# A change to a kernel

A Trainium2 kernel in raw Bass. Each change is traced through the code before it is run; then its result is given, and at the end why.

## The inputs

From the reference program:

~~~python
kernel_name = 'mk_xattn_seq_d1_seqx_r2_da25b8'
~~~

The reference program's inputs, by name, type and shape:

~~~text
x: float32 [4, 2048, 512]
ctx_1024: float32 [4, 77, 512]
mask_BxSxS2_bk1: bool [4, 2048, 77]
L0_xattn_wq: float32 [512, 512]
L0_xattn_wk: float32 [512, 512]
L0_xattn_wv: float32 [512, 512]
L0_xattn_wo: float32 [512, 512]
L0_xattn_gamma: float32 [512]
L0_xattn_beta: float32 [512]
~~~

## The kernel

This version passes the check below. Lines that stand in the diff are not repeated here, as marked.

~~~python
import numpy as np
import concourse.bass as bass
from concourse import mybir
from contextlib import ExitStack
P = 128
NB, LQ, D, H, HD, LK = 4, 2048, 512, 16, 32, 77
KT = D // P
T = NB * LQ // P
NBLK = T // 4
TB = LQ // P
# ... lines 11 to 25 stand in the diff
    x_v = x.rearrange("(t p) d -> t p d", p=P)
    out_v = out.rearrange("(t p) d -> t p d", p=P)
    def w_v(w):
        return w.rearrange("(k p) n -> p k n", p=P)
    ctx = ExitStack()
    with ctx:
        def sb(name, shape, dt=f32):
            return ctx.enter_context(nc.sbuf_tensor(name, shape, dt))
        def sem(name):
            return ctx.enter_context(nc.semaphore(name))
        wqh = sb("wqh", [P, KT, D], f32r)
        wql = sb("wql", [P, KT, D], f32r)
        woh = sb("woh", [P, KT, D], f32r)
# ... lines 39 to 47 stand in the diff
        bet = sb("bet", [P, D])
        ident = sb("ident", [P, P])
        mhalf = sb("mhalf", [P, 1])
# ... lines 51 to 61 stand in the diff
        rs = sb("rs", [P, 2, 3])
        ql0 = sb("ql0", [P, NG, D], f32r)
        ql1 = sb("ql1", [P, NG, D], f32r)
        wv_sb = sb("wv_sb", [P, KT, D])
        with ExitStack() as start:
            def early(name, shape):
                return start.enter_context(nc.sbuf_tensor(name, shape, f32))
            wk_sb = early("wk_sb", [P, KT, D])
# ... lines 70 to 87 stand in the diff
        d_y = [sem(f"d_y{i}") for i in range(YS)]
        p_k, p_v, p_q, p_s, p_tp, p_pv, p_o = (
# ... lines 90 to 104 stand in the diff
        def misc_free(pe, use):
            n = place[use] - 2
            if n < 0:
                return
# ... lines 109 to 114 stand in the diff
            for k in range(KT):
                sp.dma_start(ctx_sb[:, k, :], ctxT[:, k, :]).then_inc(d_k[k], 16)
                sp.dma_start(wk_sb[:, k, :], w_v(wk)[:, k, :]).then_inc(d_k[k], 16)
            def load_slice(n):
                if n >= NX:
                    sp.wait_ge(g_xl, n - NX + 1)
                sp.dma_start(xraw[:, n % NX, :], xT[n // KT, :, n % KT, :]).then_inc(d_xt[n % NX], 16)
            def load_res(t):
                if t >= XR:
                    sp.wait_ge(v_res, t - XR + 1)
# ... lines 125 to 137 stand in the diff
            for t in range(XR):
                load_res(t)
# ... lines 140 to 161 stand in the diff
        def _(pe):
            for k in range(KT):
                pe.wait_ge(d_k[k], 32)
                for g in range(NG):
                    mm = nc.tensor.matmul(bank[g][:, 0:NB * LK], wk_sb[:, k, g * P:(g + 1) * P], ctx_sb[:, k, :],
                                          start=(k == 0), stop=(k == KT - 1))
                    if k == KT - 1:
                        mm.then_inc(p_k, 1)
            def project_v(b):
                if b == 0:
                    pe.wait_ge(d_wv, 16)
                if b >= 2:
                    pe.wait_ge(a_v, b - 1)
                for k in range(KT):
                    last = nc.tensor.matmul(AVB[b % 2][0:LK, :], ctx_sb[:, k, b * LK:(b + 1) * LK], wv_sb[:, k, :],
                                            start=(k == 0), stop=(k == KT - 1))
                last.then_inc(p_v, 1)
            def project_q(i):
                blk, m = i // 4, i % 4
                misc_free(pe, ("q", i))
                if i >= 4:
                    pe.wait_ge(g_xl, 4 * (blk + 1))
                o = misc_bank(("q", i))
                n = 0
                for k in range(KT):
                    if i == 0:
                        pe.wait_ge(v_w, k + 1)
                        pe.wait_ge(g_xl, k + 1)
                    for w, s in ((wqh, xh), (wqh, xl), (wql, xh)):
                        last = nc.tensor.matmul(o[:], w[:, k, m * P:(m + 1) * P], s[:, blk % 2, k, :],
                                                start=(n == 0), stop=(n == 3 * KT - 1))
                        n += 1
                last.then_inc(p_q, 1)
            def scores(t, groups):
                blk, r = t // 4, t % 4
                for g in groups:
                    i = NG * t + g
                    if t == 0:
                        pe.wait_ge(v_k, 4 * g + 4)
                    pe.wait_ge(v_ql, 4 * blk + g + 1)
                    if i >= 2:
                        pe.wait_ge(v_st, i - 1)
                    o = SB[i % 2][:, 0:GW]
                    for n, (w, s) in enumerate(((qh, kh), (qh, kl), (ql, kh))):
                        last = nc.tensor.matmul(o, w[blk % 2][:, g, r * P:(r + 1) * P], s[:, g, t // TB, :],
# ... lines 207 to 242 stand in the diff
                        n += 1
# ... lines 244 to 275 stand in the diff
                return nc.scalar.activation(dst, src, ACT.Copy)
            def keep_x(n):
                act.wait_ge(d_xt[n % NX], 16 * (n // NX + 1))
                if n // KT >= 2:
                    act.wait_ge(p_q, 4 * (n // KT - 1))
                keep(xh[:, n // KT % 2, n % KT, :], xraw[:, n % NX, :]).then_inc(a_xh, 1)
            def keep_q(i):
                blk, m = i // 4, i % 4
                act.wait_ge(p_q, i + 1)
                if i == 4:
                    act.wait_ge(v_w, KT)
# ... lines 287 to 320 stand in the diff
                keep_x(k)
            act.wait_ge(v_z, 1)
            keep_k(0)
            keep_k(1)
            keep_q(0)
            keep_k(2)
            keep_q(1)
            keep_k(3)
            keep_x(4)
            keep_q(2)
            for n in range(5, 8):
                keep_x(n)
# ... lines 333 to 360 stand in the diff
            def low_k(g):
# ... lines 362 to 379 stand in the diff
                nc.vector.tensor_tensor(poison[:, ts], pf[:, 1], pf[:, 1], ALU.subtract).then_inc(v_ps, 1)
            def low_q(i):
                blk, m = i // 4, i % 4
                dve.wait_ge(a_qh, i + 1)
# ... lines 384 to 414 stand in the diff
                nc.vector.tensor_tensor(z[:, t % 2], misc_bank(("o", t))[:], xres[:, t % XR, :],
                                        ALU.add).then_inc(v_res, 1)
                dve.wait_ge(v_res, t + 1)
                nc.vector.bn_stats(st[:, t % 2], z[:, t % 2]).then_inc(v_bs, 1)
                dve.wait_ge(v_bs, t + 1)
                nc.vector.bn_aggr(mv[:, t % 2], st[:, t % 2]).then_inc(v_bn, 1)
            def standardise(o):
                w = o % YS
                dve.wait_ge(g_c, 3 * o + 3)
                if o >= YS:
# ... lines 425 to 437 stand in the diff
                                        ALU.subtract).then_inc(v_w, 1)
            dve.wait_ge(g_z, 1)
            low_k(0)
            low_k(1)
            low_q(0)
            low_k(2)
            low_q(1)
# ... lines 445 to 478 stand in the diff
            nc.gpsimd.memset(mhalf[:], -0.5)
            nc.gpsimd.memset(ident[:], 0.0).then_inc(g_id, 1)
# ... lines 481 to 486 stand in the diff
                    pool.wait_ge(p_q, 4 * (n // KT - 1))
                nc.gpsimd.tensor_tensor(xl[:, n // KT % 2, n % KT, :], xraw[:, n % NX, :],
# ... lines 489 to 499 stand in the diff
                pool.wait_ge(v_bn, o + 1)
                nc.gpsimd.tensor_scalar(rs[:, e, 0:1], mv[:, e, 1:2], EPS, poison[:, o:o + 1], ALU.add,
                                        ALU.add).then_inc(g_c, 1)
                nc.gpsimd.tensor_scalar(rs[:, e, 2:3], mv[:, e, 0:1], -1.0, 1.0, ALU.mult,
                                        ALU.mult).then_inc(g_c, 1)
                pool.wait_ge(g_c, 3 * o + 1)
                nc.gpsimd.tensor_tensor(rs[:, e, 1:2], rs[:, e, 0:1], mhalf[:], ALU.pow).then_inc(g_c, 1)
            def gain_and_shift(o):
                w = o % YS
                pool.wait_ge(v_ap, o + 1)
                nc.gpsimd.tensor_tensor(y[:, w], y[:, w], gam[:], ALU.mult).then_inc(g_ap, 1)
                pool.wait_ge(g_ap, o + 1)
# ... lines 512 to 530 stand in the diff
    from concourse.bass_utils import run_bass_kernel_spmd
    nc = bacc.Bacc("TRN2", target_bir_lowering=False, num_devices=1, dynamic_dma_scratch_size=1024)
    c = np.ascontiguousarray
    x2 = np.asarray(x).reshape(NB * LQ, D)
    arrays = {
        "x": c(x2),
# ... lines 537 to 543 stand in the diff
    out = nc.dram_tensor("out", [NB * LQ, D], mybir.dt.float32, kind="ExternalOutput").ap()
    cross_attention_layernorm(nc, *args, out)
    r = run_bass_kernel_spmd(nc, [arrays], core_ids=[0])
    return r.results[0]["out"].reshape(NB, LQ, D)
~~~

## The check

Each version is built for the chip and then run in the instruction-level simulator with its race detector on. The run must end, and the outputs must be finite and agree with the reference within bounds. A version can fail by a data race, a semaphore race, a deadlock, NaN or inf, wrong values, a read of memory that it has not written, or a refusal by the build. The simulator fills memory that was never written with NaN and refuses most reads of bytes that still belong to an earlier tile.

## Change 1, to the kernel above

~~~diff
--- before.py
+++ after.py
@@ -11,15 +11,24 @@
 GW = 4 * LK
 NG = 4
 HH = H // 2
-U = T // 2
+KM = 64
+KR = 16
 SCALE = float(np.float32(1.0) / np.sqrt(np.float32(HD)))
 EPS = 1e-5
 MASKED = -3.0e38
 XR = 2
-NX = 4
+NX = 3
 YS = 2
+STEPS = [(t, 4, half) for t in range(0, T - 4, 4) for half in range(2)]
+STEPS += [(t, 2, half) for t in (T - 4, T - 2) for half in range(2)]
+STEP_OF = {(t + r, half): e for e, (t, n, half) in enumerate(STEPS) for r in range(n)}
+E = len(STEPS)
+OUTPUTS = {t: (t - 5,) for t in range(5, T - 3)}
+OUTPUTS.update({T - 3: (T - 8, T - 7), T - 2: (T - 6, T - 5), T - 1: (T - 4,), T: (T - 3,), T + 1: (T - 2, T - 1)})
+def outputs(t):
+    return OUTPUTS.get(t, ())
 def cross_attention_layernorm(nc, x, xT, ctxT, mask, wq, wk, wv, wo, gamma, beta, out):
-    f32, f32r, bf16, u8 = mybir.dt.float32, mybir.dt.float32r, mybir.dt.bfloat16, mybir.dt.uint8
+    f32, f32r, u8 = mybir.dt.float32, mybir.dt.float32r, mybir.dt.uint8
     ALU = mybir.AluOpType
     ACT = mybir.ActivationFunctionType
     AX = mybir.AxisListType
@@ -39,9 +48,9 @@
         wol = sb("wol", [P, KT, D], f32r)
         kh = sb("kh", [P, NG, NB, GW], f32r)
         kl = sb("kl", [P, NG, NB, GW], f32r)
-        vs = sb("vs", [LK, NB, D])
-        msk = sb("msk", [P, 2, TB * LK], u8)
-        mb = sb("mb", [P, 2, TB, LK], bf16)
+        vm = sb("vm", [P, NB, 2, 4, HD])
+        vr = sb("vr", [P, NB, 2, 4, HD])
+        msk = sb("msk", [P, 2, TB, LK], u8)
         poison = sb("poison", [P, T])
         pf = sb("pf", [P, 2, TB])
         gam = sb("gam", [P, D])
@@ -51,11 +60,12 @@
         xraw = sb("xraw", [P, NX, D])
         xh = sb("xh", [P, 2, KT, D], f32r)
         xl = sb("xl", [P, 2, KT, D], f32r)
-        pr = sb("pr", [P, 2, H, LK])
+        pr = sb("pr", [P, H, LK])
+        pn = sb("pn", [P, 2, 5, P])
         nm = sb("nm", [P, 2, H])
         sm = sb("sm", [P, 2, H])
         rec = sb("rec", [P, 2, H])
-        ptr = sb("ptr", [LK, H, 2 * P])
+        ptr = sb("ptr", [P, 2, 5, D])
         xres = sb("xres", [P, XR, D])
         st = sb("st", [P, 2, 6])
         mv = sb("mv", [P, 2, 2])
@@ -70,18 +80,20 @@
             wq_raw = early("wq_raw", [P, KT, D])
             wo_raw = early("wo_raw", [P, KT, D])
             ctx_sb = early("ctx_sb", [P, KT, NB * LK])
+            vs = early("vs", [P, NB, 2, 4, 2, HD])
         qh0 = sb("qh0", [P, NG, D], f32r)
         qh1 = sb("qh1", [P, NG, D], f32r)
         z = sb("z", [P, 2, D])
         y = sb("y", [P, YS, D])
-        ah = sb("ah", [P, NG, 2 * P], f32r)
-        al = sb("al", [P, NG, 2 * P], f32r)
+        ah = sb("ah", [P, NG, D], f32r)
+        al = sb("al", [P, NG, D], f32r)
         qh, ql = (qh0, qh1), (ql0, ql1)
         bank = [ctx.enter_context(nc.psum_tensor(f"bank{i}", [P, 512], f32)) for i in range(8)]
         SB, PTB, AVB, MB = bank[0:2], bank[2:4], bank[4:6], bank[6:8]
         d_k = [sem(f"d_k{k}") for k in range(KT)]
         d_wq = [sem(f"d_wq{k}") for k in range(KT)]
         d_wv, d_wo = (sem(n) for n in ("d_wv", "d_wo"))
+        d_vm = [sem(f"d_vm{i}") for i in range(2)]
         d_msk, d_gb = [sem(f"d_msk{i}") for i in range(2)], sem("d_gb")
         d_xt = [sem(f"d_xt{i}") for i in range(NX)]
         d_xr = [sem(f"d_xr{i}") for i in range(XR)]
@@ -90,15 +102,15 @@
             sem(n) for n in ("p_k", "p_v", "p_q", "p_s", "p_tp", "p_pv", "p_o"))
         a_w, a_k, a_v, a_xh, a_qh, a_pt, a_exp, a_ah = (
             sem(n) for n in ("a_w", "a_k", "a_v", "a_xh", "a_qh", "a_pt", "a_exp", "a_ah"))
-        v_z, v_w, v_k, v_mb, v_pf, v_ps, v_ql, v_st, v_max, v_sum, v_rec, v_al, v_res, v_bs, v_bn, v_ap, v_y = (
-            sem(n) for n in ("v_z", "v_w", "v_k", "v_mb", "v_pf", "v_ps", "v_ql", "v_st", "v_max", "v_sum", "v_rec",
+        v_z, v_w, v_k, v_pf, v_ps, v_ql, v_st, v_max, v_sum, v_rec, v_al, v_res, v_bs, v_bn, v_ap, v_y = (
+            sem(n) for n in ("v_z", "v_w", "v_k", "v_pf", "v_ps", "v_ql", "v_st", "v_max", "v_sum", "v_rec",
                              "v_al", "v_res", "v_bs", "v_bn", "v_ap", "v_y"))
-        g_z, g_id, g_xl, g_norm, g_c, g_ap, g_y = (
-            sem(n) for n in ("g_z", "g_id", "g_xl", "g_norm", "g_c", "g_ap", "g_y"))
+        g_z, g_vz, g_id, g_xl, g_norm, g_c, g_ap, g_y = (
+            sem(n) for n in ("g_z", "g_vz", "g_id", "g_xl", "g_norm", "g_c", "g_ap", "g_y"))
         misc = [("q", i) for i in range(4)]
-        for t in range(T + 3):
+        for t in range(T + 2):
+            misc += [("o", o) for o in outputs(t)]
             misc += [("q", t + 4)] if t + 4 < T else []
-            misc += [("o", t - 3)] if t >= 3 else []
         place = {use: n for n, use in enumerate(misc)}
         def misc_bank(use):
             return MB[place[use] % 2]
@@ -109,6 +121,11 @@
             kind, i = misc[n]
             reader = {"q": v_ql, "o": v_res}[kind]
             pe.wait_ge(reader, i + 1)
+        def av_bank(e, gi):
+            return (SB if e == E - 1 else AVB)[gi]
+        def columns(e):
+            t, n, _ = STEPS[e]
+            return slice((t % 4) * P, (t % 4 + n) * P)
         block = ctx.enter_context(nc.Block())
         @block.sync
         def _(sp):
@@ -125,13 +142,24 @@
                 sp.dma_start(xres[:, t % XR], x_v[t]).then_inc(d_xr[t % XR], 16)
             def load_mask(b):
                 if b >= 2:
+                    sp.wait_ge(v_st, NG * TB * (b - 1))
                     sp.wait_ge(v_ps, b - 1)
-                sp.dma_start(msk[:, b % 2], mask[:, b * TB * LK:(b + 1) * TB * LK]).then_inc(d_msk[b % 2], 16)
-            load_mask(0)
+                sp.dma_start(msk[:, b % 2].rearrange("p t k -> p (t k)"),
+                             mask[:, b * TB * LK:(b + 1) * TB * LK]).then_inc(d_msk[b % 2], 16)
+            def place_v(b0, b1, done):
+                bs = slice(b0, b1)
+                for e in range(2):
+                    sp.dma_start(vm[KM * e:KM * e + KM, bs].rearrange("p b h s d -> p (b h s) d"),
+                                 vs[0:KM, bs, :, :, e, :].rearrange("p b h s d -> p (b h s) d")).then_inc(done, 16)
+                    for s in range(4):
+                        row = KM * e + KR * s
+                        sp.dma_start(vr[row + KM + KR - LK:row + KR, bs, :, s, :].rearrange("p b h d -> p (b h) d"),
+                                     vs[KM:LK, bs, :, s, e, :].rearrange("p b h d -> p (b h) d")).then_inc(done, 16)
             for k in range(KT):
                 sp.dma_start(wq_raw[:, k, :], w_v(wq)[:, k, :]).then_inc(d_wq[k], 16)
                 load_slice(k)
             sp.dma_start(wv_sb[:], w_v(wv)).then_inc(d_wv, 16)
+            load_mask(0)
             for n in range(4, 8):
                 load_slice(n)
             sp.dma_start(wo_raw[:], w_v(wo)).then_inc(d_wo, 16)
@@ -140,22 +168,29 @@
             sp.dma_start(gam[:], gamma.partition_broadcast(P)).then_inc(d_gb, 16)
             sp.dma_start(bet[:], beta.partition_broadcast(P)).then_inc(d_gb, 16)
             load_mask(1)
-            for n in range(8, 11):
+            for n in range(8, 10):
                 load_slice(n)
-            for t in range(T + 5):
-                if t + 11 < 4 * NBLK:
-                    load_slice(t + 11)
-                if t in (TB, 2 * TB):
+            for t in range(T + 3):
+                if t + 10 < 4 * NBLK:
+                    load_slice(t + 10)
+                if t == 1:
+                    sp.wait_ge(g_vz, 1)
+                    sp.wait_ge(a_v, 1)
+                    place_v(0, 1, d_vm[0])
+                if t == 3:
+                    sp.wait_ge(a_v, NB)
+                    place_v(1, NB, d_vm[1])
+                if t in (TB + 1, 2 * TB + 1):
                     load_mask(t // TB + 1)
-                if 4 <= t and t - 4 + XR < T:
-                    load_res(t - 4 + XR)
-                if t >= 5:
-                    o = t - 5
+                for o in outputs(t - 1):
                     if o < T - 2:
                         sp.wait_ge(g_y, o + 1)
                     else:
                         sp.wait_ge(v_y, 2 * (o - T + 3))
                     sp.dma_start(out_v[o], y[:, o % YS]).then_inc(d_y[o % YS], 16)
+                for o in outputs(t):
+                    if o + XR < T:
+                        load_res(o + XR)
             for i in range(YS):
                 sp.wait_ge(d_y[i], 16 * len(range(i, T, YS)))
         @block.tensor
@@ -207,36 +242,44 @@
                                                 start=(n == 0), stop=(n == 2))
                     last.then_inc(p_s, 1)
             def transpose_p(t, half):
-                pe.wait_ge(g_norm, 2 * t + half + 1)
-                for G in (2 * half, 2 * half + 1):
-                    i = 4 * t + G
-                    if i >= 2:
-                        pe.wait_ge(a_pt, i - 1)
+                n = 2 * t + half
+                pe.wait_ge(g_norm, n + 1)
+                if n >= 1:
+                    pe.wait_ge(a_pt, n)
+                for s in range(4):
+                    last = nc.tensor.transpose(PTB[0][:, s * P:(s + 1) * P], pn[:, half, s, :], ident[:])
+                last.then_inc(p_tp, 1)
+                nc.tensor.transpose(PTB[1][:, 0:P], pn[:, half, 4, :], ident[:]).then_inc(p_tp, 1)
+            def weigh_v(e):
+                t, n, half = STEPS[e]
+                b, cols = t // TB, columns(e)
+                if e == 0:
+                    pe.wait_ge(d_vm[0], 160)
+                if t == TB and half == 0:
+                    pe.wait_ge(d_vm[1], 160)
+                pe.wait_ge(a_pt, 2 * (t + n - 1) + half + 1)
+                if e == 0:
+                    pe.wait_ge(a_v, NB)
+                elif e < E - 1:
+                    pe.wait_ge(v_al, 2 * e)
+                else:
+                    pe.wait_ge(v_st, NG * T)
+                for v, first in ((vm, True), (vr, False)):
                     for j in range(4):
-                        last = nc.tensor.transpose(PTB[i % 2][0:LK, j * P:(j + 1) * P], pr[:, t % 2, 4 * G + j, :],
-                                                   ident[:])
-                    last.then_inc(p_tp, 1)
-            def weigh_v(u):
-                b = 2 * u // TB
-                for p in range(2):
-                    pe.wait_ge(a_pt, 8 * u + 4 + 2 * p + 2)
-                    if u >= 1:
-                        pe.wait_ge(v_al, 2 * (u - 1) + p + 1)
-                    for g in (2 * p, 2 * p + 1):
-                        for j in range(4):
-                            h = 4 * g + j
-                            last = nc.tensor.matmul(
-                                AVB[p][HD * j:HD * (j + 1), (g % 2) * 2 * P:(g % 2 + 1) * 2 * P],
-                                vs[:, b, h * HD:(h + 1) * HD], ptr[:, h, :], start=True, stop=True)
-                    last.then_inc(p_pv, 1)
+                        for gi in range(2):
+                            rows = slice(KM * gi, KM * gi + KM)
+                            c = j if first else 4
+                            mm = nc.tensor.matmul(av_bank(e, gi)[HD * j:HD * (j + 1), 0:n * P], v[rows, b, half, j, :],
+                                                  ptr[rows, half, c, cols], start=first, stop=not first)
+                            if not first and j == 3:
+                                mm.then_inc(p_pv, 1)
             def project_o(t):
-                u, r = t // 2, t % 2
+                r = t % 4
                 misc_free(pe, ("o", t))
                 o = misc_bank(("o", t))
                 n = 0
                 for k in range(KT):
-                    if k % 2 == 0:
-                        pe.wait_ge(v_al, 2 * u + k // 2 + 1)
+                    pe.wait_ge(v_al, 2 * STEP_OF[t, k // 2] + k % 2 + 1)
                     for w, s in ((ah, woh), (ah, wol), (al, woh)):
                         last = nc.tensor.matmul(o[:], w[:, k, r * P:(r + 1) * P], s[:, k, :],
                                                 start=(n == 0), stop=(n == 3 * KT - 1))
@@ -244,32 +287,66 @@
                 last.then_inc(p_o, 1)
             for i in range(4):
                 project_q(i)
-            for t in range(T + 3):
-                if t < T:
-                    scores(t, (0, 1))
+            for t in range(T - 4):
+                scores(t, (0, 1))
+                if t == 0:
+                    project_v(0)
                 if t == 1:
                     pe.wait_ge(g_id, 2)
-                if 1 <= t <= T:
+                if t >= 1:
                     transpose_p(t - 1, 0)
-                if t == 0:
-                    project_v(0)
-                if t + 4 < T:
-                    project_q(t + 4)
-                if t < T:
-                    scores(t, (2, 3))
+                for o in outputs(t):
+                    if o == 0:
+                        pe.wait_ge(a_w, KT + 1)
+                        pe.wait_ge(v_w, KT + 1)
+                    project_o(o)
+                if t % 4 == 0 and t >= 4:
+                    weigh_v(STEP_OF[t - 4, 0])
+                scores(t, (2, 3))
                 if t < 3:
                     project_v(t + 1)
-                if 1 <= t <= T:
+                if t >= 1:
                     transpose_p(t - 1, 1)
-                if t == 3:
-                    pe.wait_ge(a_w, KT + 1)
-                    pe.wait_ge(v_w, KT + 1)
-                if t >= 3:
-                    project_o(t - 3)
-                if 2 <= t <= T and t % 2 == 0:
-                    if t == 2:
-                        pe.wait_ge(a_v, NB)
-                    weigh_v(t // 2 - 1)
+                project_q(t + 4)
+                if t % 4 == 0 and t >= 4:
+                    weigh_v(STEP_OF[t - 4, 1])
+            t = T - 4
+            scores(t, (0, 1))
+            transpose_p(t - 1, 0)
+            project_o(t - 5)
+            weigh_v(E - 6)
+            scores(t, (2, 3))
+            transpose_p(t - 1, 1)
+            t = T - 3
+            scores(t, (0, 1))
+            transpose_p(t - 1, 0)
+            weigh_v(E - 5)
+            scores(t, (2, 3))
+            transpose_p(t - 1, 1)
+            project_o(T - 8)
+            project_o(T - 7)
+            t = T - 2
+            scores(t, (0, 1))
+            transpose_p(t - 1, 0)
+            project_o(T - 6)
+            project_o(T - 5)
+            scores(t, (2, 3))
+            transpose_p(t - 1, 1)
+            weigh_v(E - 4)
+            t = T - 1
+            scores(t, (0, 1))
+            transpose_p(t - 1, 0)
+            weigh_v(E - 3)
+            scores(t, (2, 3))
+            transpose_p(t - 1, 1)
+            project_o(T - 4)
+            transpose_p(t, 0)
+            project_o(T - 3)
+            transpose_p(t, 1)
+            weigh_v(E - 2)
+            weigh_v(E - 1)
+            project_o(T - 2)
+            project_o(T - 1)
         @block.scalar
         def _(act):
             def keep(dst, src):
@@ -287,34 +364,38 @@
                 if blk >= 2:
                     act.wait_ge(p_s, 4 * NG * (blk - 1))
                 keep(qh[blk % 2][:, m, :], misc_bank(("q", i))[:]).then_inc(a_qh, 1)
-            def keep_pt(t, G):
-                i = 4 * t + G
-                u = t // 2
-                act.wait_ge(p_tp, i + 1)
-                if u >= 1:
-                    act.wait_ge(p_pv, 2 * (u - 1) + G // 2 + 1)
-                keep(ptr[:, 4 * G:4 * G + 4, (t % 2) * P:(t % 2 + 1) * P],
-                     PTB[i % 2][0:LK, :].rearrange("p (h q) -> p h q", h=4)).then_inc(a_pt, 1)
+            def keep_pt(t, half):
+                n = 2 * t + half
+                cols = slice((t % 4) * P, (t % 4 + 1) * P)
+                act.wait_ge(p_tp, 2 * n + 1)
+                if t >= 4:
+                    act.wait_ge(p_pv, 2 * STEP_OF[t // 4 * 4 - 4, half] + 2)
+                keep(ptr[:, half, 0:4, cols], PTB[0][:].rearrange("p (c q) -> p c q", c=4))
+                act.wait_ge(p_tp, 2 * n + 2)
+                keep(ptr[:, half, 4, cols], PTB[1][:, 0:P]).then_inc(a_pt, 1)
             def exps(t, half):
                 act.wait_ge(v_max, 2 * t + half + 1)
                 for h in range(HH * half, HH * half + HH):
-                    s = pr[:, t % 2, h, :]
+                    s = pr[:, h, :]
                     last = nc.scalar.activation(s, s, ACT.Exp, bias=nm[:, t % 2, h:h + 1], scale=1.0)
                 last.then_inc(a_exp, 1)
-            def keep_a(u, p):
-                act.wait_ge(p_pv, 2 * u + p + 1)
-                if u >= 1:
-                    act.wait_ge(p_o, 2 * u)
-                keep(ah[:, 2 * p:2 * p + 2, :], AVB[p][:].rearrange("p (g q) -> p g q", g=2)).then_inc(a_ah, 1)
+            def keep_a(e):
+                t, n, half = STEPS[e]
+                for gi in range(2):
+                    act.wait_ge(p_pv, 2 * e + gi + 1)
+                    if t >= 4:
+                        act.wait_ge(p_o, t // 4 * 4)
+                    keep(ah[:, 2 * half + gi, columns(e)], av_bank(e, gi)[:, 0:n * P]).then_inc(a_ah, 1)
             def keep_k(g):
                 act.wait_ge(p_k, g + 1)
                 for j in range(4):
                     rows = slice(32 * j, 32 * j + 32)
-                    keep(kh[rows, g, :, j * LK:(j + 1) * LK],
-                         bank[g][rows, 0:NB * LK].rearrange("p (b k) -> p b k", b=NB)).then_inc(a_k, 1)
+                    nc.scalar.activation(kh[rows, g, :, j * LK:(j + 1) * LK],
+                                         bank[g][rows, 0:NB * LK].rearrange("p (b k) -> p b k", b=NB), ACT.Copy,
+                                         scale=SCALE).then_inc(a_k, 1)
             def keep_v(b):
                 act.wait_ge(p_v, b + 1)
-                keep(vs[:, b], AVB[b % 2][0:LK, :]).then_inc(a_v, 1)
+                keep(vs[0:LK, b].rearrange("p h s e d -> p (h s e d)"), AVB[b % 2][0:LK, :]).then_inc(a_v, 1)
             for k in range(KT):
                 act.wait_ge(d_wq[k], 16)
                 keep(wqh[:, k, :], wq_raw[:, k, :]).then_inc(a_w, 1)
@@ -333,28 +414,35 @@
             keep_q(3)
             act.wait_ge(d_wo, 16)
             keep(woh[:], wo_raw[:]).then_inc(a_w, 1)
-            for t in range(T + 3):
-                if t >= 3 and t % 2 == 1:
-                    keep_a((t - 3) // 2, 0)
-                    keep_a((t - 3) // 2, 1)
-                if 1 <= t <= T:
+            for t in range(T + 1):
+                if 1 <= t < T - 3:
+                    keep_q(t + 3)
+                if t % 4 == 1 and 5 <= t < T - 3:
+                    keep_a(STEP_OF[t - 5, 1])
+                if t == T - 1:
+                    keep_a(E - 4)
+                if t >= 1:
                     keep_pt(t - 1, 0)
-                    keep_pt(t - 1, 1)
+                if t == T - 3:
+                    keep_a(E - 5)
+                if t == T - 1:
+                    keep_a(E - 3)
+                if t + 8 < 4 * NBLK:
+                    keep_x(t + 8)
                 if t < T:
                     exps(t, 0)
-                if t == 0:
-                    keep_v(0)
-                if t + 4 < T:
-                    keep_q(t + 4)
-                if t + 8 < 4 * NBLK:
-                    keep_x(t + 8)
-                if 1 <= t <= T:
-                    keep_pt(t - 1, 2)
-                    keep_pt(t - 1, 3)
+                if t < 3:
+                    keep_v(t)
+                if t % 4 == 0 and 4 <= t < T:
+                    keep_a(STEP_OF[t - 4, 0])
+                if t >= 1:
+                    keep_pt(t - 1, 1)
+                if t == 2:
+                    keep_v(3)
                 if t < T:
                     exps(t, 1)
-                if t < 3:
-                    keep_v(t + 1)
+            keep_a(E - 2)
+            keep_a(E - 1)
         @block.vector
         def _(dve):
             nc.vector.memset(kh[:].bitcast(f32), 0.0).then_inc(v_z, 1)
@@ -362,18 +450,14 @@
                 for j in range(4):
                     rows = slice(32 * j, 32 * j + 32)
                     dve.wait_ge(a_k, 4 * g + j + 1)
-                    nc.vector.tensor_tensor(kl[rows, g, :, j * LK:(j + 1) * LK],
-                                            bank[g][rows, 0:NB * LK].rearrange("p (b k) -> p b k", b=NB),
-                                            kh[rows, g, :, j * LK:(j + 1) * LK].bitcast(f32),
-                                            ALU.subtract).then_inc(v_k, 1)
-            def mask_bias(b):
-                dve.wait_ge(d_msk[b % 2], 16 * (b // 2 + 1))
-                nc.vector.tensor_scalar(mb[:, b % 2].rearrange("p t k -> p (t k)"), msk[:, b % 2],
-                                        MASKED, None, ALU.mult).then_inc(v_mb, 1)
+                    nc.vector.scalar_tensor_tensor(
+                        out=kl[rows, g, :, j * LK:(j + 1) * LK],
+                        in0=bank[g][rows, 0:NB * LK].rearrange("p (b k) -> p b k", b=NB), scalar=SCALE,
+                        in1=kh[rows, g, :, j * LK:(j + 1) * LK].bitcast(f32), op0=ALU.mult,
+                        op1=ALU.subtract).then_inc(v_k, 1)
             def mask_all(b):
                 ts = slice(b * TB, (b + 1) * TB)
-                nc.vector.tensor_reduce(pf[:, 0], msk[:, b % 2].rearrange("p (t k) -> p t k", k=LK), AX.X,
-                                        ALU.min).then_inc(v_pf, 1)
+                nc.vector.tensor_reduce(pf[:, 0], msk[:, b % 2], AX.X, ALU.min).then_inc(v_pf, 1)
                 dve.wait_ge(v_pf, 2 * b + 1)
                 nc.vector.tensor_scalar(pf[:, 1], pf[:, 0], MASKED, 10.0, ALU.mult, ALU.mult).then_inc(v_pf, 1)
                 dve.wait_ge(v_pf, 2 * b + 2)
@@ -384,31 +468,36 @@
                 nc.vector.tensor_tensor(ql[blk % 2][:, m, :], misc_bank(("q", i))[:],
                                         qh[blk % 2][:, m, :].bitcast(f32), ALU.subtract).then_inc(v_ql, 1)
             def mask_max(t, half):
+                b = t // TB
                 if half == 0:
-                    dve.wait_ge(v_mb, t // TB + 1)
-                if t >= 2:
-                    dve.wait_ge(p_tp, 4 * (t - 2) + 2 * half + 2)
+                    dve.wait_ge(d_msk[b % 2], 16 * (b // 2 + 1))
+                if t >= 1:
+                    dve.wait_ge(g_norm, 2 * (t - 1) + half + 1)
                 for g in (2 * half, 2 * half + 1):
                     i = NG * t + g
                     dve.wait_ge(p_s, i + 1)
                     nc.vector.scalar_tensor_tensor(
-                        out=pr[:, t % 2, 4 * g:4 * g + 4, :], in0=SB[i % 2][:, 0:GW].rearrange("p (h k) -> p h k", h=4),
-                        scalar=SCALE, in1=mb[:, t // TB % 2, t % TB, :].unsqueeze(1).broadcast_to([P, 4, LK]),
+                        out=pr[:, 4 * g:4 * g + 4, :],
+                        in0=msk[:, b % 2, t % TB, :].unsqueeze(1).broadcast_to([P, 4, LK]), scalar=MASKED,
+                        in1=SB[i % 2][:, 0:GW].rearrange("p (h k) -> p h k", h=4),
                         op0=ALU.mult, op1=ALU.add).then_inc(v_st, 1)
                 dve.wait_ge(v_st, NG * t + 2 * half + 2)
-                nc.vector.tensor_reduce(nm[:, t % 2, HH * half:HH * half + HH], pr[:, t % 2, HH * half:HH * half + HH, :],
+                nc.vector.tensor_reduce(nm[:, t % 2, HH * half:HH * half + HH], pr[:, HH * half:HH * half + HH, :],
                                         AX.X, ALU.max, negate=True).then_inc(v_max, 1)
             def row_sums(t, half):
                 hs = slice(HH * half, HH * half + HH)
                 n = 2 * t + half + 1
                 dve.wait_ge(a_exp, n)
-                nc.vector.tensor_reduce(sm[:, t % 2, hs], pr[:, t % 2, hs, :], AX.X, ALU.add).then_inc(v_sum, 1)
+                nc.vector.tensor_reduce(sm[:, t % 2, hs], pr[:, hs, :], AX.X, ALU.add).then_inc(v_sum, 1)
                 dve.wait_ge(v_sum, n)
                 nc.vector.reciprocal(rec[:, t % 2, hs], sm[:, t % 2, hs]).then_inc(v_rec, 1)
-            def low_a(u, p):
-                dve.wait_ge(a_ah, 2 * u + p + 1)
-                nc.vector.tensor_tensor(al[:, 2 * p:2 * p + 2, :], AVB[p][:].rearrange("p (g q) -> p g q", g=2),
-                                        ah[:, 2 * p:2 * p + 2, :].bitcast(f32), ALU.subtract).then_inc(v_al, 1)
+            def low_a(e):
+                t, n, half = STEPS[e]
+                for gi in range(2):
+                    g, cols = 2 * half + gi, columns(e)
+                    dve.wait_ge(a_ah, 2 * e + gi + 1)
+                    nc.vector.tensor_tensor(al[:, g, cols], av_bank(e, gi)[:, 0:n * P], ah[:, g, cols].bitcast(f32),
+                                            ALU.subtract).then_inc(v_al, 1)
             def residual(t):
                 dve.wait_ge(p_o, t + 1)
                 dve.wait_ge(d_xr[t % XR], 16 * (t // XR + 1))
@@ -425,13 +514,15 @@
                     dve.wait_ge(d_y[w], 16 * (o // YS))
                 nc.vector.tensor_scalar(y[:, w], z[:, o % 2], rs[:, o % 2, 2:3], rs[:, o % 2, 1:2],
                                         ALU.add, ALU.mult).then_inc(v_ap, 1)
-            def gain_and_shift(o):
+            def finish(o):
                 w, n = o % YS, 2 * (o - T + 2)
-                dve.wait_ge(v_ap, o + 1)
-                nc.vector.tensor_tensor(y[:, w], y[:, w], gam[:], ALU.mult).then_inc(v_y, 1)
+                dve.wait_ge(g_c, 3 * o + 3)
+                dve.wait_ge(d_y[w], 16 * (o // YS))
+                nc.vector.scalar_tensor_tensor(out=y[:, w], in0=z[:, o % 2], scalar=rs[:, o % 2, 2:3], in1=gam[:],
+                                               op0=ALU.add, op1=ALU.mult).then_inc(v_y, 1)
                 dve.wait_ge(v_y, n + 1)
-                nc.vector.tensor_tensor(y[:, w], y[:, w], bet[:], ALU.add).then_inc(v_y, 1)
-            mask_bias(0)
+                nc.vector.scalar_tensor_tensor(out=y[:, w], in0=y[:, w], scalar=rs[:, o % 2, 1:2], in1=bet[:],
+                                               op0=ALU.mult, op1=ALU.add).then_inc(v_y, 1)
             for k in range(KT):
                 dve.wait_ge(a_w, k + 1)
                 nc.vector.tensor_tensor(wql[:, k, :], wq_raw[:, k, :], wqh[:, k, :].bitcast(f32),
@@ -445,34 +536,43 @@
             low_k(3)
             low_q(2)
             low_q(3)
-            for t in range(T + 4):
-                if 1 <= t <= T:
+            for t in range(T):
+                if 1 <= t < T - 3:
+                    low_q(t + 3)
+                if t % 4 == 1 and 5 <= t < T - 3:
+                    low_a(STEP_OF[t - 5, 1])
+                if t == T - 1:
+                    low_a(E - 4)
+                if t >= 1:
                     row_sums(t - 1, 1)
-                if t < T:
-                    mask_max(t, 0)
-                if t >= 3 and t % 2 == 1 and (t - 3) // 2 < U:
-                    low_a((t - 3) // 2, 0)
-                    low_a((t - 3) // 2, 1)
+                mask_max(t, 0)
                 if t == 0:
                     dve.wait_ge(a_w, KT + 1)
                     nc.vector.tensor_tensor(wol[:], wo_raw[:], woh[:].bitcast(f32), ALU.subtract).then_inc(v_w, 1)
-                if t >= 5:
-                    standardise(t - 5)
-                if t >= 4:
-                    residual(t - 4)
-                if t == T + 3:
-                    gain_and_shift(T - 2)
-                if t < T:
-                    row_sums(t, 0)
-                    mask_max(t, 1)
-                if t + 4 < T:
-                    low_q(t + 4)
-                if t % TB == 8 and t // TB + 1 < NB:
-                    mask_bias(t // TB + 1)
-                if t % TB == 2 and t < T:
+                if t % 4 == 0 and t >= 4:
+                    low_a(STEP_OF[t - 4, 0])
+                if t == T - 3:
+                    low_a(E - 5)
+                if t == T - 1:
+                    low_a(E - 3)
+                for o in outputs(t - 1):
+                    standardise(o)
+                mask_max(t, 1)
+                row_sums(t, 0)
+                for o in outputs(t):
+                    residual(o)
+                if t % TB == 2:
                     mask_all(t // TB)
-            standardise(T - 1)
-            gain_and_shift(T - 1)
+            row_sums(T - 1, 1)
+            residual(T - 3)
+            standardise(T - 4)
+            low_a(E - 2)
+            low_a(E - 1)
+            standardise(T - 3)
+            residual(T - 2)
+            finish(T - 2)
+            residual(T - 1)
+            finish(T - 1)
         @block.gpsimd
         def _(pool):
             nc.gpsimd.memset(kl[:].bitcast(f32), 0.0).then_inc(g_z, 1)
@@ -481,6 +581,7 @@
             pool.wait_ge(g_id, 1)
             nc.gpsimd.affine_select(out=ident[:], in_=ident[:], compare_op=ALU.not_equal, fill=1.0, base=0,
                                     pattern=[[-1, P]], channel_multiplier=1).then_inc(g_id, 1)
+            nc.gpsimd.memset(vr[:], 0.0).then_inc(g_vz, 1)
             def low_x(n):
                 pool.wait_ge(a_xh, n + 1)
                 if n // KT >= 2:
@@ -489,11 +590,15 @@
                                         xh[:, n // KT % 2, n % KT, :].bitcast(f32), ALU.subtract).then_inc(g_xl, 1)
             def normalise(t, half):
                 hs = slice(HH * half, HH * half + HH)
-                n = 2 * t + half + 1
-                pool.wait_ge(v_rec, n)
-                nc.gpsimd.tensor_tensor(pr[:, t % 2, hs, :], pr[:, t % 2, hs, :],
-                                        rec[:, t % 2, hs].unsqueeze(2).broadcast_to([P, HH, LK]),
-                                        ALU.mult).then_inc(g_norm, 1)
+                pool.wait_ge(v_rec, 2 * t + half + 1)
+                if t >= 1:
+                    pool.wait_ge(p_tp, 2 * (2 * (t - 1) + half) + 2)
+                nc.gpsimd.tensor_tensor(pn[:, half, 0:4, :].rearrange("p s (e k) -> p (s e) k", e=2), pr[:, hs, 0:KM],
+                                        rec[:, t % 2, hs].unsqueeze(2).broadcast_to([P, HH, KM]), ALU.mult)
+                nc.gpsimd.tensor_tensor(pn[:, half, 4, :].rearrange("p (e s k) -> p s e k", e=2, s=4),
+                                        pr[:, hs, LK - KR:LK].rearrange("p (s e) k -> p s e k", e=2),
+                                        rec[:, t % 2, hs].rearrange("p (s e) -> p s e", e=2).unsqueeze(3)
+                                        .broadcast_to([P, 4, 2, KR]), ALU.mult).then_inc(g_norm, 1)
             def deviation(o):
                 e = o % 2
                 pool.wait_ge(v_ps, o // TB + 1)
@@ -512,19 +617,25 @@
                 nc.gpsimd.tensor_tensor(y[:, w], y[:, w], bet[:], ALU.add).then_inc(g_y, 1)
             for n in range(8):
                 low_x(n)
-            for t in range(T + 4):
-                if 1 <= t <= T:
+            for t in range(T):
+                for o in outputs(t - 1):
+                    deviation(o)
+                if t >= 1:
                     normalise(t - 1, 1)
                 if t + 8 < 4 * NBLK:
                     low_x(t + 8)
-                if t >= 4:
-                    deviation(t - 4)
-                if t < T:
-                    normalise(t, 0)
-                if 5 <= t < T + 3:
-                    if t == 5:
+                for o in outputs(t - 1):
+                    if o == 0:
                         pool.wait_ge(d_gb, 32)
-                    gain_and_shift(t - 5)
+                    gain_and_shift(o)
+                normalise(t, 0)
+            normalise(T - 1, 1)
+            deviation(T - 4)
+            deviation(T - 3)
+            gain_and_shift(T - 4)
+            gain_and_shift(T - 3)
+            deviation(T - 2)
+            deviation(T - 1)
 def kernel(x, ctx_1024, mask_BxSxS2_bk1, L0_xattn_wq, L0_xattn_wk, L0_xattn_wv, L0_xattn_wo,
            L0_xattn_gamma, L0_xattn_beta):
     import concourse.bacc as bacc
@@ -537,7 +648,7 @@
         "xT": c(x2.reshape(NBLK, 512, KT, P).transpose(0, 3, 2, 1)),
         "ctxT": c(np.asarray(ctx_1024).reshape(NB * LK, KT, P).transpose(2, 1, 0)),
         "mask": c(np.asarray(mask_BxSxS2_bk1).reshape(T, P, LK).transpose(1, 0, 2).reshape(P, T * LK)),
-        "wq": c(L0_xattn_wq), "wk": c(L0_xattn_wk), "wv": c(L0_xattn_wv), "wo": c(L0_xattn_wo),
+        "wq": c(L0_xattn_wq), "wk": c(L0_xattn_wk), "wv": c(L0_xattn_wv), "wo": c(np.asarray(L0_xattn_wo).reshape(2, 4, 2, HD, D).transpose(0, 2, 1, 3, 4).reshape(D, D)),
         "gamma": c(L0_xattn_gamma), "beta": c(L0_xattn_beta),
     }
     args = [nc.dram_tensor(n, a.shape, mybir.dt.from_np(a.dtype), kind="ExternalInput").ap() for n, a in arrays.items()]
~~~

### Trace

Step 1. Hunks in order.
- Constants: NX 4→3, KM=64, KR=16; STEPS, STEP_OF, E, OUTPUTS are new.
- Buffers: `vs` leaves the persistent set and becomes the last `early` buffer; `vm`, `vr`, `pn` are new; `mb` goes; `pr` is single; `ptr` is [P,2,5,D]; `ah`, `al` double to [P,4,512].
- Semaphores: d_vm[2], g_vz new; v_mb gone. Helpers `av_bank`, `columns`; the misc order changes.
- sync: mask load reshaped with a v_st wait, `place_v`, new load and store positions.
- tensor: one half's five transposes into PTB[0], PTB[1]; `weigh_v(e)` in 64-row tiles; unrolled tail.
- scalar: `keep_pt`, `keep_a`, scaled `keep_k`, `keep_v` into `vs`.
- vector: masking straight from msk, `low_a(e)`, `finish`, new order.
- gpsimd: vr memset, two-part `normalise`, new order.
- host: wo rows permuted.

Step 2. Space. Bytes per partition: four weights 32768; kh+kl 39424; vm+vr 8192; msk 2464; poison+pf 384; gam+bet 4096; ident+mhalf 516; xraw 6144; xh+xl 32768; pr 4928; pn 5120; nm, sm, rec 384; ptr 20480; xres 4096; st, mv, rs 88; ql0+ql1 16384; wv_sb 8192. Sum 186428. The overlaid region is the larger of early (8192·3+4928+8192 = 37696) and later (16384+8192+16384 = 40960). Total 227388 against 229376−1024 = 228352. It fits, with about 70 bytes of rounding on the small ones, and only because of the overlay.

Step 3. NX=3 at start. `load_slice(3)` waits g_xl>=1. low_x(0) needs a_xh 1, which needs wq slice 0 and x slice 0, both issued earlier. Slice 7 waits g_xl>=5: keep_x(4) follows keep_q(1), needing p_q 2 and wq slice 3, issued before. Slice 10 (t=0) waits g_xl>=8, and low_x(7) runs in the preamble. Slice 11 waits 9: keep_x(8) comes before exps(0,0) and needs p_q 4. No cycle here.

Step 4. V placement. vs rows 0..76 are keys. vm gets keys 0..63 at rows 64e; vr gets keys 64..76 at rows row+3..row+15, the rest zero by memset, ordered by `sp.wait_ge(g_vz, 1)`. pn column block 4 takes keys 61..76, whose first three meet zero rows. Each call makes 2·(1+4)=10 DMAs = 160, matching `wait_ge(d_vm[0], 160)`; only the full count is tested, so completion order does not matter.

Step 5. `weigh_v` banks. gi=0 reads rows 0..63 into AVB[0], gi=1 rows 64..127 into AVB[1]: different row tiles in different banks. vm matmuls start quadrant j with first, vr adds to the same columns. Each clear covers only quadrant j of that bank, so groups do not disturb one another. The last step uses SB after `wait_ge(v_st, NG * T)`, which covers the final score reads.

Step 6. ptr and PTB. transpose_p waits a_pt n before rewriting PTB. keep_pt's first copy carries no increment, but the second on the same strict-FIFO engine raises a_pt. For t=4, p_pv>=2·STEP_OF[0,half]+2 protects ptr columns 0..127; STEP_OF[0,0]=0 gives 2, the two increments of step 0.

Step 7. pr reuse. mask_max(1,0) waits g_norm 1, mask_max(1,1) waits 2. normalise(1,0) waits p_tp 2 before rewriting pn half 0. Both readers are covered.

Step 8. Overlay. `start` closes before qh0 is allocated. Offsets from its base: wk_sb 0, wq_raw 8192, wo_raw 16384, ctx_sb 24576, vs 29504..37696. Then qh0 0, qh1 8192, z 16384, y 20480, ah 24576..32768, al 32768..40960. Does every old reader finish before each new writer?
- qh0/wk_sb: keep_q(0) waits p_q 1, after the K matmuls on the tensor queue.
- qh1/wq_raw: `act.wait_ge(v_w, KT)` at i==4.
- z, y/wo_raw: wol waits a_w 5, and residual(0) waits p_o 1, raised by project_o(0) after `pe.wait_ge(v_w, KT + 1)`.
- ah/ctx_sb: keep_a(0) waits p_pv 1, raised after all project_v matmuls.
- ah g2, g3 and al over vs: the readers are the `place_v` DMAs.

Step 9. vs takes 2048 bytes per batch. al g=0 occupies 32768..34816, which is vs offset 3264..5312: the end of batch 1 and the start of batch 2. Its first write is low_a(0), STEPS[0]=(0,4,0), in vector iteration t=4. Those vs bytes are read by `place_v(1, NB, d_vm[1])`, issued by sync at t=3 after a_v>=4.

Step 10. Does anything order the DMAs before low_a(0)? low_a(0) waits a_ah 1; keep_a(0) waits p_pv 1; weigh_v(0) waits d_vm[0]>=160, a_pt>=7, a_v>=NB. d_vm[0] covers batch 0 only. a_v>=NB says vs was written, not that the DMA has read it. d_vm[1] is waited only under `if t == TB and half == 0`, at t=16 of STEPS, whose weigh_v is issued in PE iteration 20. Could another sync DMA imply it? keep_x(12) at scalar t=4 uses slice 12, issued at sync t=2, before place_v(1,..); slice 14 comes later and is not needed yet. The Trainium skill's DMA page denies FIFO completion per issuing engine. Nor does sync have to reach iteration 3 before the compute queues reach low_a(0): slice 12 is already loaded. Nothing closes this.

Step 11. Same hole for ah: keep_a(1), in scalar t=5, writes g2, g3 = 28672..32768, covering vs batch 0 (covered by d_vm[0]) and batch 1 up to offset 3264 (uncovered). low_a(1) writes al g2 from 36864, inside batch 3's bytes.

Step 12. Remaining places. load_mask(2) at t=17 waits v_st 64 and v_ps 1, both reached by tile 15. `finish` computes ((z−mean)·gam)·rstd+bet, equal to the earlier form, with a v_y wait between its two halves. The host's wo permutation (half, s, e)→(half, e, s) matches ah row group 2·half+gi with quadrant j=s. No cycle appears at t=4: weigh_v(1) needs v_al 2, produced before mask_max(4,1).

Step 13. Weighing: arithmetic, space and bank use hold. The one open fault is the unordered pair of place_v(1,NB) reading vs and low_a(0) writing al over the same bytes, with keep_a(1) next. It is unordered on every schedule, so a race detector should report it; wrong values would follow only if the DMAs were late. The forecast is a data race in SBUF.

Verdict before the run: it fails with a data race (chance of passing: 10 in 100).

### Result

The version failed with a data race.

~~~text
RaceCondition: Single-core race (core 0)
WRITE(al) without proper synchronization with prior op READ(vs) that updates d_vm1 to 16, but this WRITE only waited on d_vm1 >= 0. The prior op is SDMA packets on HWDGE queue of SP (qSPDynamicHW) engines 0,1,2,3,4,5,6,7,8,9,10,11,12,13,14,15 (#44 on engine 0).
Prior Instruction I-110 :  SP DMACopy wait:S[a_v]>=4 out=[dt.float32@vm_set+256:[[1024, 64], [32, 24], [1, 32]]] in=[dt.float32@vs_set+512:[[2048, 64], [64, 24], [1, 32]]] queue=qSPDynamicHW mode=Copy oob_is_err=True cce_op=AluOpType.bypass single_packet=False ant_dge_precooked=False  update:S[d_vm1]+=16
Current Instruction I-7861 : DVE TensorTensor wait:S[a_ah]>=1 out=[dt.float32r@al_set:[[2048, 128], [1, 512]]] in=[dt.float32@bank4_set:[[512, 128], [1, 512]], dt.float32@ah_set:[[2048, 128], [1, 512]]] op=AluOpType.subtract  update:S[v_al]++1
~~~

## Trying a fix

Steps 9, 10 and 11 found this. I-7861 is low_a(0), writing al after a_ah 1; I-110 is a place_v read of vs that raises d_vm1, whose first wait is at t == TB. A repair can put all 160 of d_vm[1] before weigh_v(0)'s p_pv, which covers keep_a(1) too.

~~~diff
--- before.py
+++ after.py
@@ -256,5 +256,4 @@
                 if e == 0:
                     pe.wait_ge(d_vm[0], 160)
-                if t == TB and half == 0:
                     pe.wait_ge(d_vm[1], 160)
                 pe.wait_ge(a_pt, 2 * (t + n - 1) + half + 1)
~~~

Every vs read now ends before p_pv rises, hence before keep_a(0), low_a(0) and keep_a(1). Later weigh_v calls inherit the wait through the tensor queue. The new risk is a deadlock, but sync's t=3 needs a_v 4 and g_xl 11, both reached from work queued before weigh_v(0). Space and counts are unchanged. The first race may still have hidden another in the reordered tail; walking its waits shows none. Chance of passing: 84 in 100.

The patched version passed the check.

The pass bears out the cause, and the patch cures the fault; it was not run on a chip. The wait stands slightly earlier than needed: `weigh_v(0)` can no longer overlap the `place_v(1, NB, d_vm[1])` DMAs, though it reads nothing they write. Waits for 160 before `low_a(0)` on the vector queue and before `keep_a(1)` on the scalar queue, with the one at `t == TB` kept, should leave that overlap; that variant was not run.

## Why change 1 failed

The deciding rule is the Trainium skill's DMA page's: only the full completion count shows that a DMA is done. Before the change `vs` was a persistent buffer that shared no bytes with `ah` or `al`, and the tensor engine read it directly, so no DMA read had to end before they were written.

On a chip a late DMA would copy `al` values into `vm` (not run), so harm is possible.

The trace in hindsight. The forecast of a data race was right, and steps 9 and 10 decided it. Recounted: 29504 = 24576+4928; 32768−29504 = 3264; a_pt 7 = 2·3+0+1; `weigh_v` for t=16 comes in tensor iteration 20; the space total is 227388. Step 2's "about 70 bytes of rounding" is an estimate, though the version did build. The result settles step 10's question whether another sync DMA orders the pair: none does. Step 11's second place was not named by the message; the patched version closes it with the same early wait, since `weigh_v(1)` follows `weigh_v(0)` on the tensor queue.

To carry over. When a buffer moves into a region that later tensors reuse, compute the byte offsets and check that every compute-engine write to shared bytes is ordered after the full completion count of each DMA that reads those bytes of the old buffer. A wait on the semaphore that says the buffer was filled, or on an earlier batch's DMA, does not do this.
